# A change to a kernel

A Trainium2 kernel in raw Bass for eight cores. Each change is traced through the code before it is run; then its result is given, and at the end why.

## The inputs

From the reference program:

~~~python
kernel_name = 'mk_seq_preln_d1_jaxref_r4_98ef9d'
_drawn_inputs = setup_inputs
def setup_inputs(seed: int=0):
    np.random.seed(seed)
    _w = jnp.asarray
    def _L0_attn_setup():
        import jax, jax.numpy as jnp
        import numpy as np
        D_MODEL = 256
        NUM_HEADS = 16
        key = jax.random.key(seed)
        ks = jax.random.split(key, 5)
        x = jax.random.normal(ks[0], (1, 1024, D_MODEL), dtype=jnp.float32)
        scale = 0.02
        wq = jax.random.normal(ks[1], (D_MODEL, D_MODEL), dtype=jnp.float32) * scale
        wk = jax.random.normal(ks[2], (D_MODEL, D_MODEL), dtype=jnp.float32) * scale
        wv = jax.random.normal(ks[3], (D_MODEL, D_MODEL), dtype=jnp.float32) * scale
        wo = jax.random.normal(ks[4], (D_MODEL, D_MODEL), dtype=jnp.float32) * scale
        return {'x': x, 'wq': wq, 'wk': wk, 'wv': wv, 'wo': wo}
    _L0_attn_in = _L0_attn_setup()
    def _L0_ffn_setup():
        import jax, jax.numpy as jnp
        import numpy as np
        DIM = 256
        def _reference_tuple_inner(x, W_r, W_k, W_v, mu_r, mu_k):
            B, T, C = x.shape
            x_prev = jnp.concatenate([jnp.zeros((B, 1, C), x.dtype), x[:, :-1, :]], axis=1)
            xr = mu_r * x + (1.0 - mu_r) * x_prev
            xk = mu_k * x + (1.0 - mu_k) * x_prev
            r = jax.nn.sigmoid(jnp.einsum('btc,dc->btd', xr, W_r))
            k = jnp.einsum('btc,dc->btd', xk, W_k)
            k_act = jnp.square(jax.nn.relu(k))
            out = r * jnp.einsum('btc,dc->btd', k_act, W_v)
            new_state = x[:, -1, :]
            return (out, new_state)
        key = jax.random.key(seed)
        ks = jax.random.split(key, 6)
        B, T, C = (8, 512, DIM)
        x = jax.random.normal(ks[0], (B, T, C), dtype=jnp.float32)
        s = 1.0 / np.sqrt(C)
        W_r = jax.random.uniform(ks[1], (C, C), jnp.float32, -s, s)
        W_k = jax.random.uniform(ks[2], (C, C), jnp.float32, -s, s)
        W_v = jax.random.uniform(ks[3], (C, C), jnp.float32, -s, s)
        mu_r = jax.random.uniform(ks[4], (C,), jnp.float32)
        mu_k = jax.random.uniform(ks[5], (C,), jnp.float32)
        return {'x': x, 'W_r': W_r, 'W_k': W_k, 'W_v': W_v, 'mu_r': mu_r, 'mu_k': mu_k}
    _L0_ffn_in = _L0_ffn_setup()
    _d = {'L0_attn_x': _L0_attn_in['x'], 'L0_attn_wq': _L0_attn_in['wq'], 'L0_attn_wk': _L0_attn_in['wk'], 'L0_attn_wv': _L0_attn_in['wv'], 'L0_attn_wo': _L0_attn_in['wo'], 'L0_ffn_W_r': _L0_ffn_in['W_r'], 'L0_ffn_W_k': _L0_ffn_in['W_k'], 'L0_ffn_W_v': _L0_ffn_in['W_v'], 'L0_ffn_mu_r': _L0_ffn_in['mu_r'], 'L0_ffn_mu_k': _L0_ffn_in['mu_k']}
    _x0 = _d['L0_attn_x']
    _d['L0_attn_x'] = jax.random.normal(jax.random.fold_in(jax.random.key(seed), 1), (1, 4096, 256), dtype=_x0.dtype)
    del _x0
    return _d
def setup_inputs(seed=0):
    import zlib
    import numpy as np
    out = dict(_drawn_inputs(seed))
    spreads = {}
    factors = {'L0_attn_wq': 8.0,
     'L0_attn_wk': 8.0,
     'L0_attn_wv': 8.0,
     'L0_attn_wo': 8.0,
     'L0_ffn_W_r': 11.889,
     'L0_ffn_mu_r': 35.788,
     'L0_ffn_W_k': 2.727,
     'L0_ffn_mu_k': 4.516}
    for name, (base, spread) in spreads.items():
        noise = np.random.default_rng([zlib.crc32(name.encode()), seed]).standard_normal(out[name].shape)
        drawn = base * np.exp(spread * noise) if base else spread * noise
        out[name] = jnp.asarray(drawn.astype(out[name].dtype))
    for name, factor in factors.items():
        out[name] = (out[name] * factor).astype(out[name].dtype)
    return out
~~~

## The kernel

This version passes the check below. Parts that the changes do not touch are left out, as marked.

~~~python
from contextlib import ExitStack
import numpy as np
import concourse.bass as bass
from concourse import mybir
ALU = mybir.AluOpType
ACT = mybir.ActivationFunctionType
AXX = mybir.AxisListType.X
F32 = mybir.dt.float32
F16 = mybir.dt.float16
P = 128
S, D, H = 4096, 256, 16
CORES = 8
DK = D // H
NC = D // P
T = 512
NT = S // T
TB = T // P
KB = S // P
MINI_RUN = P // CORES
BANDS = 8
BAND = (S - P) // BANDS
RUN = BAND // CORES
SLOTS = BANDS + 1
RC = RUN + 1
MC = MINI_RUN + 1
MAIN = BANDS * RC
Q = MAIN + MC
UT = 4
TQ = MAIN // UT
GROUPS = 4
GH = H // GROUPS
PAIRS = H // 2
PARTS = 3
KR = PARTS * DK
KX = KR + SLOTS
KM = KX + 2
VW = DK + 1
VB = H * VW
EPS = 1e-5
TINY = 1e-30
BIG = 2.0 ** 15
K_SCALE = 2.0 ** 8
Q_SCALE = 2.0 ** 10
SCORE_BANKS = 4
RING = 3
PSLOTS = 6
LAG = 1
AHEAD_START, AHEAD_LENGTH = 0.9, 0.86
TURN_AT = 0.4
RSLOTS = 2
PART_CHUNKS = [("q",), (0,), (1, 2), (3, 4), (5, 6), (7,)]
RUN_KEYS = [P + BAND * (r + 1) for r in range(BANDS)]
RUN_CHUNKS = [-(-k // T) for k in RUN_KEYS]
SLOT_BLOCKS = [-(-(P + BAND * i) // P) for i in range(SLOTS)]
def own_block(i):
    return 4 * i - 3
def first_slot(kb):
    return min(i for i in range(1, SLOTS) if kb < SLOT_BLOCKS[i])
def make_blocks():
    blocks = []
    for kb in range(KB):
        i0 = first_slot(kb)
        n = MAIN - RC * (i0 - 1)
        if blocks and blocks[-1][1] == i0 and (len(blocks[-1][0]) + 1) * n <= T:
            blocks[-1][0].append(kb)
        else:
            blocks.append(([kb], i0, n))
    return blocks
BLOCKS = make_blocks()
SMALL = T // 2
MAXIMA = 2 * (BANDS + 1)
LOWEST = -3e38
def max_steps(g, c):
    steps = []
    for r in range(BANDS):
        if c < RUN_CHUNKS[r]:
            steps += [("max", g, r, c, a) for a in ((2,) if RUN_KEYS[r] - T * c <= SMALL else (0, 1))]
    return steps
def spread(first, second):
    out, done = [], 0
    for n, step in enumerate(first):
        out.append(step)
        upto = (n + 1) * len(second) // len(first)
        out += second[done:upto]
        done = upto
    return out + second[done:]
def make_plan():
    values = [("value", j, half) for j in range(NT) for half in range(2)]
    def part_steps(p):
        steps = []
        for j in PART_CHUNKS[p]:
            for oc in range(2):
                steps += [("project", j, oc)] + ([("project_mini", oc)] if j == "q" else [])
            steps += [("split", j)]
        return steps + [("bands", p)]
    def chunk_maxima(*chunks):
        return [step for c in chunks for step in max_steps(0, c)]
# ... lines 98 to 112 left out
    first = chunk_maxima(3, 4)
# ... lines 114 to 120 left out
    last = len(BLOCKS) - 1
    for g in range(GROUPS):
        at = float(g)
        for b, (kbs, _, n) in enumerate(BLOCKS):
# ... lines 125 to 157 left out
WORK = ("wturn", "beta", "project", "project_mini", "value", "max", "mini_max", "turn_max", "mini_pv", "ctx_turn",
        "ctx_turn_mini", "back", "back_mini", "attn_early", "attn", "turn2", "up", "gate", "down")
CONTEXT_PARTS = [(0, slice(0, P), 2), (1, slice(0, P // 2), 3), (1, slice(P // 2, P), 4)]
def tiles_of(t):
    return ([(2 * t, TQ), (2 * t + 1, TQ)], 2 * TQ * t, 2 * TQ) if t < 2 else ([(UT, MC)], MAIN, MC)
def attention_mix(nc, a):
    plan = make_plan()
    number, count, unit_of, units, score_unit, score_steps = {}, {}, {}, [], {}, []
    for step in plan:
# ... lines 167 to 178 left out
    bank_of, before, last_in, before_scores = [], [], {}, []
    first_score, last_score = plan.index(score_steps[0]), plan.index(("ctx_out", GROUPS - 1))
    for u, step in enumerate(units):
# ... lines 182 to 188 left out
    def dram(name, shape, dt):
        return nc.dram_tensor(name, shape, dt, kind="Internal").ap()
# ... lines 191 to 194 left out
    with ExitStack() as ctx:
        def sb(name, shape, dt=F32):
            return ctx.enter_context(nc.sbuf_tensor(name, shape, dt))
        def psum(name, shape):
            return ctx.enter_context(nc.psum_tensor(name, shape, F32))
        def sem(name):
            return ctx.enter_context(nc.semaphore(name))
        keys = sb("keys", [P, PAIRS, S], F16)
        queries = sb("queries", [P, PAIRS, BANDS, 2, RC], F16)
        queries_mini = sb("queries_mini", [P, PAIRS, 2, MC], F16)
        values = sb("values", [P, KB * VB + 32 - VW])
        x_in = values[:, 0:NT * TB * D].rearrange("p (j k c) -> p j k c", j=NT, k=TB)
# ... lines 207 to 214 left out
        def mix_tensor(shape):
            size = int(np.prod(shape))
            first = taken[0]
            taken[0] += size
            assert taken[0] <= NT * NC * T
            return shared[:, first:first + size].rearrange("p (a b) -> p a b", a=shape[0])
# ... lines 221 to 235 left out
        wT = {name: sb(name + "T", [P, NC, D]) for name in ("wk", "wq", "wv")}
# ... lines 237 to 242 left out
        eye = sb("eye", [P, P])
        eye_h = sb("eye_h", [P, P], F16)
        ones = sb("ones", [P, P])
        tri = sb("tri", [RUN, 2, RC], F16)
        tri_mini = sb("tri_mini", [MINI_RUN, 2, MC], F16)
        eye_big = sb("eye_big", [RUN, P], F16)
        halo_flags = sb("halo_flags", [P, MC])
        bn = sb("bn", [P, UT + 1, 6])
        mean_var = sb("mean_var", [P, UT + 1, 2])
# ... lines 252 to 258 left out
        norms = sb("norms", [P, NC])
        beta_sq = sb("beta_sq", [P, 1])
        q_factor = sb("q_factor", [P, NC])
        row_max = sb("row_max", [2 * RC, 2, 2 * BANDS, NT])
        recip = sb("recip", [P, UT + 1, GH])
        neg_max = sb("neg_max", [2 * RC, 2, MAXIMA])
        max_parts = sb("max_parts", [2 * RC, 2, 2, MAXIMA], F16)
        max_turned = sb("max_turned", [2 * MAXIMA, 2, 2 * RC], F16)
        ve2 = sb("ve2", [P, 2, UT + 1])
        mv2 = sb("mv2", [P, UT + 1, 2])
        mix_old = mixed[:, 0:2 * NC * (Q + 2)].rearrange("p (m c t) -> p m c t", m=2, c=NC)
# ... lines 270 to 272 left out
        consts_loaded = sem("consts_loaded")
# ... lines 274 to 276 left out
        ones_ready = sem("ones_ready")
        zeros_ready = sem("zeros_ready")
# ... lines 279 to 290 left out
        pow_ready = sem("pow_ready")
# ... lines 292 to 305 left out
        max_done = sem("max_done")
# ... lines 307 to 309 left out
        m_mini_loaded = [sem(f"m_mini_loaded{g}") for g in range(GROUPS)]
        m_loaded = [sem(f"m_loaded{g}") for g in range(GROUPS)]
# ... lines 312 to 342 left out
        def wait_released(eng, step):
            eng.wait_ge(released_by[step[0]], number[step] + 1)
        mixed_through = [sum(step[0] == "turn2" and step[1] <= t for step in plan) for t in range(3)]
        def old_start(t):
            return MAIN + 1 if t == 2 else tiles_of(t)[1]
        def columns_of(which):
            return MAIN if which == "q" else T
        def by_run(rows, e):
            return rows.rearrange("k a r e q -> k (a r) e q")[:, :, e]
        def halves(which):
            if which == "q":
                return q_hi, q_lo
            return tuple(half[:, part_of[which] % 2, :, split_span(which)] for half in (hi, lo))
        def free_parts(eng, which):
            part = part_of[which]
            if which == PART_CHUNKS[part][0] and part - 2 > part_of["q"]:
                wait_bands(eng, PART_CHUNKS[part - 2][0])
        def split_span(which):
            first = T * PART_CHUNKS[part_of[which]].index(which)
            return slice(first, first + (Q if which == "q" else T))
        def put_band(eng, part, band, source):
            span = slice(T * PART_CHUNKS[part][0], T * (PART_CHUNKS[part][-1] + 1))
            for oc in range(2):
                for e in range(2):
                    first = 64 * e + DK * band
                    eng.dma_start(keys[first:first + DK, PAIRS // 2 * oc:PAIRS // 2 * (oc + 1), span],
                                  source[64 * e:64 * e + 64, part % 2, oc, 0:span.stop - span.start])\
                        .then_inc((low_placed if source is lo else high_placed)[part], 16)
        def wait_bands(eng, which):
            if which in ("q", "q_mini"):
                eng.wait_ge(q_placed[which == "q_mini"], 16 * 2 * PARTS)
            else:
                eng.wait_ge(high_placed[part_of[which]], 16 * 8)
                eng.wait_ge(low_placed[part_of[which]], 16 * 4)
        def pair(g, e_or_a):
            return PAIRS // 2 * (g // 2) + 2 * (g % 2) + e_or_a
        max_through = {g: max(number[s] for s in plan if s[0] == "max" and s[1] == g) + 1 for g in range(GROUPS)}
        block = ctx.enter_context(nc.Block())
        @block.sync
        def _(sp):
            for step in plan:
# ... lines 384 to 401 left out
                        .then_inc(rows_placed[part], 16)
                elif kind == "rows_load":
                    e = step[1]
                    sp.wait_ge(zeros_ready, 4)
                    rows, fill = slice(64 * e + KR, 64 * e + 64), 64 - KR
                    sp.dma_start(keys[rows, :, 0:T], a["key_rows"][:, 0:T].unsqueeze(1).broadcast_to([fill, PAIRS, T]))\
                        .then_inc(rows_loaded, 16)
                    sp.dma_start(by_run(queries[rows], e), a["query_rows"].rearrange("k a (r q) -> k (a r) q", q=RC))\
                        .then_inc(rows_loaded, 16)
                    sp.dma_start(queries_mini[rows, :, e], a["query_rows_mini"]).then_inc(rows_loaded, 16)
                elif kind == "rstd":
                    part = step[1]
                    chunk = PART_CHUNKS[part]
                    sp.wait_ge(rstd_ready, part + 1)
                    if part == part_of["q"]:
                        sp.dma_start(rstd_q[0:MAIN].rearrange("(u p) -> p u", p=TQ), rstd[0:TQ, KB:KB + UT],
                                     allow_slow_non_contiguous=True).then_inc(rstd_stored[part], 16)
                        sp.dma_start(rstd_q[MAIN:Q].unsqueeze(1), rstd[0:MC, KB + UT:KB + UT + 1]).then_inc(rstd_stored[part], 16)
                    else:
                        sp.dma_start(rstd_k[T * chunk[0]:T * (chunk[-1] + 1)].rearrange("(k p) -> p k", p=P),
                                     rstd[:, TB * chunk[0]:TB * (chunk[-1] + 1)],
                                     allow_slow_non_contiguous=True).then_inc(rstd_stored[part], 16)
                elif kind == "rstd_load":
                    part = step[1]
# ... lines 426 to 443 left out
                elif kind == "q_load":
                    _, n, mini = step
                    sp.wait_ge(q_stored[n][mini], 16 * 2)
                    for band in ((0, 2), (1,))[n]:
                        for e in range(2):
                            rows = slice(64 * e + DK * band, 64 * e + DK * (band + 1))
                            if mini:
                                sp.dma_start(queries_mini[rows, :, e], q_parts_mini[n, e]).then_inc(q_placed[1], 16)
                            else:
                                sp.dma_start(by_run(queries[rows], e),
                                             q_parts[n, e].rearrange("d a (r q) -> d (a r) q", q=RC)).then_inc(q_placed[0], 16)
                elif kind == "bands":
                    part = step[1]
# ... lines 457 to 464 left out
                elif kind == "m_load":
# ... lines 466 to 468 left out
                    for e in range(2):
                        for part in range(2):
                            row, first = 64 * e + KX + part, MAXIMA * part
                            sp.dma_start(by_run(queries[row:row + 1, pairs], e),
                                         max_turned[first:first + 2 * BANDS, g % 2, RC * e:RC * (e + 1)])\
                                .then_inc(m_loaded[g], 16)
                    for e in range(2):
                        for part in range(2):
                            row, first = 64 * e + KX + part, MAXIMA * part
                            sp.dma_start(queries_mini[row:row + 1, pairs, e],
                                         max_turned[first + 2 * BANDS:first + MAXIMA, g % 2, MC * e:MC * (e + 1)])\
                                .then_inc(m_mini_loaded[g], 16)
                elif kind == "out":
                    t = step[1]
# ... lines 483 to 490 left out
        def _(pool):
            nc.gpsimd.memset(half_minus[:], -0.5).then_inc(ones_ready, 1)
            nc.gpsimd.memset(pow_by[:, 0:2], -0.5).then_inc(ones_ready, 1)
            nc.gpsimd.memset(pow_by[:, 2:4], 0.5).then_inc(ones_ready, 1)
            nc.gpsimd.memset(pow_by[:, 4:5], -0.5).then_inc(ones_ready, 1)
            nc.gpsimd.memset(pow_by[:, 5:6], 0.5).then_inc(ones_ready, 1)
            nc.gpsimd.memset(ones[:], 1.0).then_inc(ones_ready, 1)
            nc.gpsimd.memset(max_parts[:], 0.0).then_inc(ones_ready, 1)
            pool.wait_ge(ones_ready, 7)
            nc.gpsimd.memset(by_run(queries[64:128], 0), 0.0).then_inc(zeros_ready, 1)
            nc.gpsimd.memset(queries_mini[64:128, :, 0], 0.0).then_inc(zeros_ready, 1)
            pool.wait_ge(zeros_ready, 2)
            for step in plan:
                kind = step[0]
                if step == ("wstat", "wk"):
                    pool.wait_ge(pow_in_ready, 1)
                    nc.gpsimd.tensor_tensor(pow_out[:, 0:4], pow_in[:, 0:4], pow_by[:, 0:4], ALU.pow)\
                        .then_inc(pow_ready, 1)
                    pool.wait_ge(pow_ready, 1)
                    nc.gpsimd.memset(by_run(queries[0:64], 1), 0.0).then_inc(zeros_ready, 1)
                    nc.gpsimd.memset(queries_mini[0:64, :, 1], 0.0).then_inc(zeros_ready, 1)
                    pool.wait_ge(zeros_ready, 4)
                elif kind == "beta":
                    pool.wait_ge(pow_in_ready, 2)
                    nc.gpsimd.tensor_tensor(pow_out[:, 4:6], pow_in[:, 4:6], pow_by[:, 4:6], ALU.pow)\
                        .then_inc(pow_ready, 1)
                elif kind == "ones":
                    j = step[1]
                    pool.wait_ge(stats_ready, number["stats", min(j + 1, NT - 1)] + 1)
                    chunk = values[:, TB * VB * j:TB * VB * (j + 1)].rearrange("p (n v) -> p n v", v=VW)
                    last = nc.gpsimd.memset(chunk[:, :, DK:VW], 1.0)
# ... lines 522 to 524 left out
                elif kind == "rstd":
                    part = step[1]
                    chunk = PART_CHUNKS[part]
                    pool.wait_ge(stats_ready, number["stats", chunk[-1]] + 1)
                    if part == part_of["q"]:
                        spans = [(TQ, KB, KB + UT), (MC, KB + UT, KB + UT + 1)]
# ... lines 531 to 536 left out
                elif kind == "split":
                    n, w = number[step], Q if step[1] == "q" else T
                    pool.wait_ge(hi_ready, n + 1)
                    free_parts(pool, step[1])
                    high, low = halves(step[1])
                    nc.gpsimd.tensor_tensor(low, product[:, n % 2, :, 0:w], high, ALU.subtract).then_inc(lo_ready, 1)
                elif kind == "bands":
                    part = step[1]
                    if part != part_of["q"]:
                        pool.wait_ge(lo_ready, split_through[part])
                        put_band(pool, part, PARTS - 1, lo)
                elif kind == "stats2":
                    t = step[1]
                    tiles, _, _ = tiles_of(t)
                    i0, p = tiles[0]
                    pool.wait_ge(var2_ready, t + 1)
                    nc.gpsimd.tensor_tensor(ve2[0:p, 1, i0:i0 + len(tiles)], ve2[0:p, 0, i0:i0 + len(tiles)],
                                            half_minus[0:p, 0:len(tiles)], ALU.pow).then_inc(rstd2_ready, 1)
                elif step == ("ctx_turn", GROUPS - 1):
                    pool.wait_ge(values_done, count["pv"])
                    nc.gpsimd.memset(mix_old[:, :, :, 0:1], 0.0)
                    nc.gpsimd.memset(mix_old[:, :, :, MAIN + 1:MAIN + 2], 0.0).then_inc(old_zero, 1)
        @block.scalar
        def _(act):
            act.dma_start(eye[:], a["eye"]).then_inc(eye_loaded, 16)
            act.dma_start(eye_h[:], a["eye_h"]).then_inc(consts_loaded, 16)
            for x in range(2):
                act.dma_start(tri[:, x], a["tri"]).then_inc(consts_loaded, 16)
                act.dma_start(tri_mini[:, x], a["tri"][0:MINI_RUN, 0:MC]).then_inc(consts_loaded, 16)
            act.dma_start(eye_big[:], a["eye_big"]).then_inc(consts_loaded, 16)
            act.dma_start(halo_flags[:], a["halo_flags"]).then_inc(consts_loaded, 16)
            act.dma_start(mu[:, 0], a["mu_k"]).then_inc(consts_loaded, 16)
            act.dma_start(mu[:, 1], a["mu_r"]).then_inc(consts_loaded, 16)
            for step in plan:
                kind = step[0]
# ... lines 572 to 574 left out
                if kind == "wturn":
                    act.wait_ge(work_ready, u + 1)
                    nc.scalar.copy(wT[step[1]][:].rearrange("p c o -> p (c o)"), bank).then_inc(wT_ready, 1)
                elif kind == "value":
                    _, j, half = step
# ... lines 580 to 588 left out
                elif kind == "split":
# ... lines 590 to 593 left out
                    free_parts(act, step[1])
                    nc.scalar.copy(halves(step[1])[0], product[:, n % 2, :, 0:w]).then_inc(hi_ready, 1)
                elif kind == "turn_max":
                    g = step[1]
                    act.wait_ge(work_ready, u + 1)
                    if g >= 2:
                        act.wait_ge(m_loaded[g - 2], 16 * 4)
                        act.wait_ge(m_mini_loaded[g - 2], 16 * 4)
                    nc.scalar.copy(max_turned[:, g % 2], bank[0:2 * MAXIMA].bitcast(F16)[:, 0:2 * RC])\
                        .then_inc(max_turned_ready, 1)
                elif kind == "score":
                    _, g, b, h = step
                    s = number[step]
                    w = 2 * MC if b < 0 else len(BLOCKS[b][0]) * BLOCKS[b][2]
                    if s == 0:
                        act.wait_ge(pow_ready, 2)
                    act.wait_ge(scores_ready, s + 1)
                    if s >= PSLOTS:
# ... lines 612 to 618 left out
                elif kind == "mini_pv":
                    g = step[1]
                    act.wait_ge(work_ready, u + 1)
                    if g >= 2:
                        act.wait_ge(work_ready, unit_of["ctx_turn_mini", g - 2] + 1)
                    nc.scalar.copy(ctx_sb_mini[:, g % 2], bank[:, 0:MC]).then_inc(ctx_mini_ready, 1)
                elif kind == "ctx_out":
                    g = step[1]
                    act.wait_ge(values_done, number["pv", g, len(BLOCKS) - 1] + 1)
                    if g:
                        act.wait_ge(work_ready, unit_of["ctx_turn", g - 1] + 1)
                    nc.scalar.copy(ctx_sb[:], ctx_ps[:, 0:MAIN]).then_inc(ctx_ready, 1)
                elif step == ("back", 2):
                    c, rows, _ = CONTEXT_PARTS[step[1]]
                    act.wait_ge(work_ready, u + 1)
                    act.wait_ge(back_ready, 2)
                    nc.scalar.copy(ctxT[rows, c, 0:MAIN], bank[rows, 0:MAIN]).then_inc(back_ready, 1)
                elif step == ("back_mini", 2):
                    c, rows, _ = CONTEXT_PARTS[step[1]]
                    act.wait_ge(work_ready, u + 1)
                    act.wait_ge(back_mini_ready, 2)
                    nc.scalar.copy(ctxT[rows, c, MAIN:Q], bank[rows, 0:MC]).then_inc(back_mini_ready, 1)
                elif kind == "mix":
                    t = step[1]
# ... lines 643 to 671 left out
        def _(dve):
            chain = [0]
            def link(ins):
                chain[0] += 1
                ins.then_inc(dve_chain, 1)
                dve.wait_ge(dve_chain, chain[0])
            def statistics(tiles, mv):
                for i, p, src in tiles:
                    last = nc.vector.bn_stats(bn[0:p, i], src)
                link(last)
                for i, p, src in tiles:
                    last = nc.vector.bn_aggr(mv[0:p, i], bn[0:p, i])
                link(last)
            nc.vector.memset(row_max[:], LOWEST).then_inc(lowest_ready, 1)
            for step in plan:
# ... lines 687 to 709 left out
                elif kind == "wscale":
# ... lines 711 to 713 left out
                    if name == "wq":
                        dve.wait_ge(pow_ready, 2)
                        link(nc.vector.tensor_scalar(q_factor[:], pow_out[:, 2:4], pow_out[:, 4:5], None, ALU.mult))
                    for k in range(NC):
# ... lines 718 to 751 left out
                                            rstd_row[:, part_of["q"] % RSLOTS, MAIN:Q], ALU.mult)\
                        .then_inc(product_mini_ready, 1)
                elif kind == "max":
                    _, g, r, c, x = step
                    w = min(T, RUN_KEYS[r] - T * c)
                    dve.wait_ge(work_ready, u + 1)
                    if number[step] == 0:
                        dve.wait_ge(lowest_ready, 1)
                    if g >= 2 and r == 0 and c == 0 and x == 0:
                        dve.wait_ge(max_parts_ready, g - 1)
                    if x < 2:
                        nc.vector.reduce_max(row_max[:, g % 2, BANDS * x + r, c:c + 1], bank[0:2 * RC, 0:w], AXX)\
                            .then_inc(max_done, 1)
                    else:
                        dst = row_max[:, g % 2].rearrange("p (a r) c -> p a r c", a=2)[:, :, r, c]
                        nc.vector.reduce_max(dst, bank[0:2 * RC].rearrange("p (a k) -> p a k", a=2)[:, :, 0:w], AXX)\
                            .then_inc(max_done, 1)
                elif kind == "mini_max":
                    g = step[1]
                    dve.wait_ge(work_ready, u + 1)
# ... lines 772 to 776 left out
                elif kind == "negmax":
                    g = step[1]
                    dve.wait_ge(max_done, max_through[g])
                    dve.wait_ge(mini_max_done, g + 1)
                    if g == 0:
                        dve.wait_ge(ones_ready, 7)
                    if g >= 2:
                        dve.wait_ge(max_turned_ready, g - 1)
                    link(nc.vector.tensor_reduce(neg_max[:, g % 2, 0:2 * BANDS], row_max[:, g % 2], AXX, ALU.max,
                                                 negate=True))
                    spans = [(2 * RC, slice(0, 2 * BANDS)), (2 * MC, slice(2 * BANDS, MAXIMA))]
                    for p, cols in spans:
                        last = nc.vector.tensor_scalar(max_parts[0:p, g % 2, 0, cols], neg_max[0:p, g % 2, cols], 1 / BIG,
                                                       None, ALU.mult)
# ... lines 791 to 808 left out
                elif kind == "back" and step[1] < 2:
                    c, rows, _ = CONTEXT_PARTS[step[1]]
                    dve.wait_ge(work_ready, u + 1)
                    nc.vector.tensor_copy(ctxT[rows, c, 0:MAIN], bank[rows, 0:MAIN]).then_inc(back_ready, 1)
                elif kind == "back_mini" and step[1] < 2:
                    c, rows, _ = CONTEXT_PARTS[step[1]]
                    dve.wait_ge(work_ready, u + 1)
                    nc.vector.tensor_copy(ctxT[rows, c, MAIN:Q], bank[rows, 0:MC]).then_inc(back_mini_ready, 1)
                elif kind in ("attn_early", "attn"):
                    t = step[1]
                    tiles, _, _ = tiles_of(t)
                    i0, p = tiles[0]
                    n = len(tiles)
                    if step == ("attn_early", 0):
                        dve.wait_ge(v_ready, count["value"])
                        dve.wait_ge(consts_loaded, 16 * 9)
                        nc.vector.tensor_scalar(one_minus_mu[:], mu[:], -1.0, 1.0, ALU.mult, ALU.add)
                    dve.wait_ge(work_ready, u + 1)
                    before_it = xq if kind == "attn_early" else x2
# ... lines 828 to 884 left out
        def _(pe):
            def own_bank(u):
                if u == first_late:
                    pe.wait_ge(probs_ready, count["score"])
                if before[u] is not None:
                    wait_released(pe, before[u])
                return banks[:, bank_of[u]]
            def masked(dst, left, right):
                return nc.tensor.matmul(dst, left, right, start=False, stop=True)
            for step in plan:
                kind = step[0]
                u = unit_of.get(step)
# ... lines 897 to 936 left out
                                                    start=(c == 0), stop=(c == NC - 1))
                    last.then_inc(work_ready, 1)
                elif kind == "max":
                    _, g, r, c, h = step
                    w = min(T, RUN_KEYS[r] - T * c)
                    if number[step] == 0:
                        pe.wait_ge(rows_loaded, 16 * 6)
                        pe.wait_ge(zeros_ready, 4)
                        pe.wait_ge(consts_loaded, 16 * 9)
                    wait_bands(pe, "q")
                    wait_bands(pe, c)
                    if c:
                        pe.wait_ge(rows_placed[part_of[c]], 16 * 2)
                    bank = own_bank(u)
                    own = P * own_block(r + 1) - T * c
                    for n, x in enumerate((0, 1) if h == 2 else (h,)):
                        dst = bank[0:2 * RC, SMALL * n:SMALL * n + w]
                        last = nc.tensor.matmul(dst, queries[:, pair(g, x), r].rearrange("p e q -> p (e q)"),
                                                keys[:, pair(g, x), T * c:T * c + w], start=True, stop=not 0 <= own < w)
                        if 0 <= own < w:
                            last = masked(dst[:, own:own + RUN], tri[:].rearrange("k e q -> k (e q)"), eye_big[:, 0:RUN])
                    last.then_inc(work_ready, 1)
                elif kind == "mini_max":
                    g = step[1]
# ... lines 961 to 968 left out
                elif kind == "turn_max":
                    g = step[1]
                    pe.wait_ge(max_parts_ready, g + 1)
                    nc.tensor.transpose(own_bank(u)[0:2 * MAXIMA].bitcast(F16)[:, 0:2 * RC],
                                        max_parts[:, g % 2].rearrange("p r m -> p (r m)"), eye_h[0:2 * RC, 0:2 * RC])\
                        .then_inc(work_ready, 1)
                elif kind == "score":
                    _, g, b, h = step
                    s = number[step]
                    pe.wait_ge(m_mini_loaded[g] if b < 0 else m_loaded[g], 16 * 4)
                    if s >= 2:
                        pe.wait_ge(probs_ready, s - 1)
                    else:
# ... lines 982 to 984 left out
                    if b < 0:
                        for x in range(2):
                            for e in range(2):
                                dst = out[:, e, MC * x:MC * (x + 1)]
                                nc.tensor.matmul(dst, keys[:, pair(g, x), 0:P], queries_mini[:, pair(g, x), e], start=True,
                                                 stop=False)
                                last = masked(dst, eye_big[0:MINI_RUN], tri[0:MINI_RUN, 0, 0:MC])
                    else:
                        kbs, i0, n = BLOCKS[b]
                        for k, kb in enumerate(kbs):
                            for e in range(2):
                                last = nc.tensor.matmul(out[:, e, n * k:n * (k + 1)],
                                                        keys[:, pair(g, h), P * kb:P * (kb + 1)],
                                                        queries[:, pair(g, h), i0 - 1:BANDS, e], start=True,
                                                        stop=(kb != own_block(i0)))
                            if kb == own_block(i0):
                                for e in range(2):
                                    last = masked(out[:, e, n * k:n * k + RC], eye_big[:], tri[:, 0])
                    last.then_inc(scores_ready, 1)
                elif kind == "mini_pv":
                    g = step[1]
# ... lines 1006 to 1017 left out
                elif kind == "pv":
                    _, g, b = step
                    kbs, _, n = BLOCKS[b]
                    first = score_unit[g, b, 0]
                    pe.wait_ge(probs_ready, first + 2)
                    if b == 0 and g:
                        pe.wait_ge(ctx_ready, g)
# ... lines 1025 to 1101 left out
def key_order(core):
    order, band_of, run_of = [], [], []
    for band in range(SLOTS):
        start, size, run = (0, P, MINI_RUN) if band == 0 else (P + BAND * (band - 1), BAND, RUN)
        own = list(range(start + run * core, start + run * (core + 1)))
        others = [t for t in range(start, start + size) if t not in own]
        before = 0 if band == 0 else P * own_block(band) - start
        tokens = others[:before] + own + others[before:]
        order += tokens
        band_of += [band] * size
        run_of += [(t - start) // run for t in tokens]
    return np.array(order), np.array(band_of), np.array(run_of)
def kernel(L0_attn_x, L0_attn_wq, L0_attn_wk, L0_attn_wv, L0_attn_wo, L0_ffn_W_r, L0_ffn_W_k, L0_ffn_W_v,
# ... lines 1115 to 1120 left out
    rows = [DK * (2 * (PAIRS // 2 * oc + q) + e) + d
            for oc in range(2) for e in range(2) for d in range(DK) for q in range(PAIRS // 2)]
# ... lines 1123 to 1129 left out
    shared["eye"] = np.eye(P, dtype=np.float32)
    shared["eye_h"] = np.eye(P, dtype=np.float16)
    shared["eye_big"] = (BIG * np.eye(RUN, P)).astype(np.float16)
    tri = np.where(np.arange(RUN)[:, None] > np.arange(RC)[None] - 1, -BIG, 0.0).astype(np.float16)
    shared["tri"] = tri
    query_rows = np.zeros((64 - KR, Q), np.float16)
    query_rows[0, MAIN:] = BIG
    for i in range(1, SLOTS):
        query_rows[i, RC * (i - 1):RC * i] = BIG
    query_rows = np.repeat(query_rows[:, None], PAIRS, axis=1)
# ... lines 1140 to 1142 left out
    for core in range(CORES):
# ... lines 1144 to 1170 left out
    args = {name: nc.dram_tensor(f"core_{name}", v.shape, mybir.dt.from_np(v.dtype), kind="ExternalInput").ap()
            for name, v in in_maps[0].items()}
    args["out"] = nc.dram_tensor("out", (TQ, UT, D), F32, kind="ExternalOutput").ap()
    args["out_mini"] = nc.dram_tensor("out_mini", (MC, D), F32, kind="ExternalOutput").ap()
# ... lines 1175 to 1185 left out
~~~

## The check

Each version is built for the chip and then run in the instruction-level simulator with its race detector on. The run must end, and the outputs must be finite and agree with the reference within bounds. A version can fail by a data race, a semaphore race, a deadlock, NaN or inf, wrong values, a read of memory that it has not written, or a refusal by the build. The simulator fills memory that was never written with NaN and refuses most reads of bytes that still belong to an earlier tile.

## Change 1, to the kernel above

~~~diff
--- before.py
+++ after.py
@@ -22,6 +22,7 @@
 RUN = BAND // CORES
 SLOTS = BANDS + 1
 RC = RUN + 1
+RS = 64
 MC = MINI_RUN + 1
 MAIN = BANDS * RC
 Q = MAIN + MC
@@ -67,14 +68,13 @@
             blocks.append(([kb], i0, n))
     return blocks
 BLOCKS = make_blocks()
-SMALL = T // 2
 MAXIMA = 2 * (BANDS + 1)
 LOWEST = -3e38
 def max_steps(g, c):
     steps = []
     for r in range(BANDS):
         if c < RUN_CHUNKS[r]:
-            steps += [("max", g, r, c, a) for a in ((2,) if RUN_KEYS[r] - T * c <= SMALL else (0, 1))]
+            steps += [("max", g, r, c, e) for e in range(2)]
     return steps
 def spread(first, second):
     out, done = [], 0
@@ -200,7 +200,7 @@
         def sem(name):
             return ctx.enter_context(nc.semaphore(name))
         keys = sb("keys", [P, PAIRS, S], F16)
-        queries = sb("queries", [P, PAIRS, BANDS, 2, RC], F16)
+        queries = sb("queries", [P, PAIRS, BANDS, RS], F16)
         queries_mini = sb("queries_mini", [P, PAIRS, 2, MC], F16)
         values = sb("values", [P, KB * VB + 32 - VW])
         x_in = values[:, 0:NT * TB * D].rearrange("p (j k c) -> p j k c", j=NT, k=TB)
@@ -243,9 +243,9 @@
         eye = sb("eye", [P, P])
         eye_h = sb("eye_h", [P, P], F16)
         ones = sb("ones", [P, P])
-        tri = sb("tri", [RUN, 2, RC], F16)
+        tri = sb("tri", [P, RS], F16)
         tri_mini = sb("tri_mini", [MINI_RUN, 2, MC], F16)
-        eye_big = sb("eye_big", [RUN, P], F16)
+        eye_big = sb("eye_big", [P, P], F16)
         halo_flags = sb("halo_flags", [P, MC])
         bn = sb("bn", [P, UT + 1, 6])
         mean_var = sb("mean_var", [P, UT + 1, 2])
@@ -259,11 +259,11 @@
         norms = sb("norms", [P, NC])
         beta_sq = sb("beta_sq", [P, 1])
         q_factor = sb("q_factor", [P, NC])
-        row_max = sb("row_max", [2 * RC, 2, 2 * BANDS, NT])
+        row_max = sb("row_max", [P, 2, 2 * BANDS, NT])
         recip = sb("recip", [P, UT + 1, GH])
-        neg_max = sb("neg_max", [2 * RC, 2, MAXIMA])
-        max_parts = sb("max_parts", [2 * RC, 2, 2, MAXIMA], F16)
-        max_turned = sb("max_turned", [2 * MAXIMA, 2, 2 * RC], F16)
+        neg_max = sb("neg_max", [P, 2, MAXIMA])
+        max_parts = sb("max_parts", [P, 2, 2, MAXIMA], F16)
+        max_turned = sb("max_turned", [2 * MAXIMA, 2, P], F16)
         ve2 = sb("ve2", [P, 2, UT + 1])
         mv2 = sb("mv2", [P, UT + 1, 2])
         mix_old = mixed[:, 0:2 * NC * (Q + 2)].rearrange("p (m c t) -> p m c t", m=2, c=NC)
@@ -347,8 +347,10 @@
             return MAIN + 1 if t == 2 else tiles_of(t)[1]
         def columns_of(which):
             return MAIN if which == "q" else T
-        def by_run(rows, e):
-            return rows.rearrange("k a r e q -> k (a r) e q")[:, :, e]
+        def head_rows(e):
+            return slice(64 * e, 64 * e + 64)
+        def by_run(rows):
+            return rows.rearrange("k a r q -> k (a r) q")[:, :, 0:RC]
         def halves(which):
             if which == "q":
                 return q_hi, q_lo
@@ -402,11 +404,11 @@
                         .then_inc(rows_placed[part], 16)
                 elif kind == "rows_load":
                     e = step[1]
-                    sp.wait_ge(zeros_ready, 4)
+                    sp.wait_ge(zeros_ready, 3)
                     rows, fill = slice(64 * e + KR, 64 * e + 64), 64 - KR
                     sp.dma_start(keys[rows, :, 0:T], a["key_rows"][:, 0:T].unsqueeze(1).broadcast_to([fill, PAIRS, T]))\
                         .then_inc(rows_loaded, 16)
-                    sp.dma_start(by_run(queries[rows], e), a["query_rows"].rearrange("k a (r q) -> k (a r) q", q=RC))\
+                    sp.dma_start(by_run(queries[rows]), a["query_rows"].rearrange("k a (r q) -> k (a r) q", q=RC))\
                         .then_inc(rows_loaded, 16)
                     sp.dma_start(queries_mini[rows, :, e], a["query_rows_mini"]).then_inc(rows_loaded, 16)
                 elif kind == "rstd":
@@ -450,7 +452,7 @@
                             if mini:
                                 sp.dma_start(queries_mini[rows, :, e], q_parts_mini[n, e]).then_inc(q_placed[1], 16)
                             else:
-                                sp.dma_start(by_run(queries[rows], e),
+                                sp.dma_start(by_run(queries[rows]),
                                              q_parts[n, e].rearrange("d a (r q) -> d (a r) q", q=RC)).then_inc(q_placed[0], 16)
                 elif kind == "bands":
                     part = step[1]
@@ -469,9 +471,10 @@
                     for e in range(2):
                         for part in range(2):
                             row, first = 64 * e + KX + part, MAXIMA * part
-                            sp.dma_start(by_run(queries[row:row + 1, pairs], e),
-                                         max_turned[first:first + 2 * BANDS, g % 2, RC * e:RC * (e + 1)])\
-                                .then_inc(m_loaded[g], 16)
+                            for x in range(2):
+                                sp.dma_start(queries[row:row + 1, pair(g, x), :, 0:RC],
+                                             max_turned[first + BANDS * e:first + BANDS * (e + 1), g % 2, RS * x:RS * x + RC])\
+                                    .then_inc(m_loaded[g], 16)
                     for e in range(2):
                         for part in range(2):
                             row, first = 64 * e + KX + part, MAXIMA * part
@@ -497,19 +500,17 @@
             nc.gpsimd.memset(ones[:], 1.0).then_inc(ones_ready, 1)
             nc.gpsimd.memset(max_parts[:], 0.0).then_inc(ones_ready, 1)
             pool.wait_ge(ones_ready, 7)
-            nc.gpsimd.memset(by_run(queries[64:128], 0), 0.0).then_inc(zeros_ready, 1)
+            nc.gpsimd.memset(queries[:, :, :, RC:RS], 0.0).then_inc(zeros_ready, 1)
+            pool.wait_ge(zeros_ready, 1)
             nc.gpsimd.memset(queries_mini[64:128, :, 0], 0.0).then_inc(zeros_ready, 1)
-            pool.wait_ge(zeros_ready, 2)
+            nc.gpsimd.memset(queries_mini[0:64, :, 1], 0.0).then_inc(zeros_ready, 1)
+            pool.wait_ge(zeros_ready, 3)
             for step in plan:
                 kind = step[0]
                 if step == ("wstat", "wk"):
                     pool.wait_ge(pow_in_ready, 1)
                     nc.gpsimd.tensor_tensor(pow_out[:, 0:4], pow_in[:, 0:4], pow_by[:, 0:4], ALU.pow)\
                         .then_inc(pow_ready, 1)
-                    pool.wait_ge(pow_ready, 1)
-                    nc.gpsimd.memset(by_run(queries[0:64], 1), 0.0).then_inc(zeros_ready, 1)
-                    nc.gpsimd.memset(queries_mini[0:64, :, 1], 0.0).then_inc(zeros_ready, 1)
-                    pool.wait_ge(zeros_ready, 4)
                 elif kind == "beta":
                     pool.wait_ge(pow_in_ready, 2)
                     nc.gpsimd.tensor_tensor(pow_out[:, 4:6], pow_in[:, 4:6], pow_by[:, 4:6], ALU.pow)\
@@ -560,10 +561,10 @@
         def _(act):
             act.dma_start(eye[:], a["eye"]).then_inc(eye_loaded, 16)
             act.dma_start(eye_h[:], a["eye_h"]).then_inc(consts_loaded, 16)
-            for x in range(2):
-                act.dma_start(tri[:, x], a["tri"]).then_inc(consts_loaded, 16)
-                act.dma_start(tri_mini[:, x], a["tri"][0:MINI_RUN, 0:MC]).then_inc(consts_loaded, 16)
-            act.dma_start(eye_big[:], a["eye_big"]).then_inc(consts_loaded, 16)
+            for e in range(2):
+                act.dma_start(tri[64 * e:64 * e + RUN], a["tri"]).then_inc(consts_loaded, 16)
+                act.dma_start(eye_big[64 * e:64 * e + RUN], a["eye_big"]).then_inc(consts_loaded, 16)
+                act.dma_start(tri_mini[:, e], a["tri"][0:MINI_RUN, 0:MC]).then_inc(consts_loaded, 16)
             act.dma_start(halo_flags[:], a["halo_flags"]).then_inc(consts_loaded, 16)
             act.dma_start(mu[:, 0], a["mu_k"]).then_inc(consts_loaded, 16)
             act.dma_start(mu[:, 1], a["mu_r"]).then_inc(consts_loaded, 16)
@@ -597,9 +598,9 @@
                     g = step[1]
                     act.wait_ge(work_ready, u + 1)
                     if g >= 2:
-                        act.wait_ge(m_loaded[g - 2], 16 * 4)
+                        act.wait_ge(m_loaded[g - 2], 16 * 8)
                         act.wait_ge(m_mini_loaded[g - 2], 16 * 4)
-                    nc.scalar.copy(max_turned[:, g % 2], bank[0:2 * MAXIMA].bitcast(F16)[:, 0:2 * RC])\
+                    nc.scalar.copy(max_turned[:, g % 2], bank[0:2 * MAXIMA].bitcast(F16)[:, 0:P])\
                         .then_inc(max_turned_ready, 1)
                 elif kind == "score":
                     _, g, b, h = step
@@ -752,20 +753,14 @@
                                             rstd_row[:, part_of["q"] % RSLOTS, MAIN:Q], ALU.mult)\
                         .then_inc(product_mini_ready, 1)
                 elif kind == "max":
-                    _, g, r, c, x = step
+                    _, g, r, c, e = step
                     w = min(T, RUN_KEYS[r] - T * c)
                     dve.wait_ge(work_ready, u + 1)
                     if number[step] == 0:
                         dve.wait_ge(lowest_ready, 1)
-                    if g >= 2 and r == 0 and c == 0 and x == 0:
+                    if g >= 2 and r == 0 and c == 0 and e == 0:
                         dve.wait_ge(max_parts_ready, g - 1)
-                    if x < 2:
-                        nc.vector.reduce_max(row_max[:, g % 2, BANDS * x + r, c:c + 1], bank[0:2 * RC, 0:w], AXX)\
-                            .then_inc(max_done, 1)
-                    else:
-                        dst = row_max[:, g % 2].rearrange("p (a r) c -> p a r c", a=2)[:, :, r, c]
-                        nc.vector.reduce_max(dst, bank[0:2 * RC].rearrange("p (a k) -> p a k", a=2)[:, :, 0:w], AXX)\
-                            .then_inc(max_done, 1)
+                    nc.vector.reduce_max(row_max[:, g % 2, BANDS * e + r, c:c + 1], bank[:, 0:w], AXX).then_inc(max_done, 1)
                 elif kind == "mini_max":
                     g = step[1]
                     dve.wait_ge(work_ready, u + 1)
@@ -784,7 +779,7 @@
                         dve.wait_ge(max_turned_ready, g - 1)
                     link(nc.vector.tensor_reduce(neg_max[:, g % 2, 0:2 * BANDS], row_max[:, g % 2], AXX, ALU.max,
                                                  negate=True))
-                    spans = [(2 * RC, slice(0, 2 * BANDS)), (2 * MC, slice(2 * BANDS, MAXIMA))]
+                    spans = [(P, slice(0, 2 * BANDS)), (2 * MC, slice(2 * BANDS, MAXIMA))]
                     for p, cols in spans:
                         last = nc.vector.tensor_scalar(max_parts[0:p, g % 2, 0, cols], neg_max[0:p, g % 2, cols], 1 / BIG,
                                                        None, ALU.mult)
@@ -821,7 +816,7 @@
                     n = len(tiles)
                     if step == ("attn_early", 0):
                         dve.wait_ge(v_ready, count["value"])
-                        dve.wait_ge(consts_loaded, 16 * 9)
+                        dve.wait_ge(consts_loaded, 16 * 10)
                         nc.vector.tensor_scalar(one_minus_mu[:], mu[:], -1.0, 1.0, ALU.mult, ALU.add)
                     dve.wait_ge(work_ready, u + 1)
                     before_it = xq if kind == "attn_early" else x2
@@ -889,8 +884,8 @@
                 if before[u] is not None:
                     wait_released(pe, before[u])
                 return banks[:, bank_of[u]]
-            def masked(dst, left, right):
-                return nc.tensor.matmul(dst, left, right, start=False, stop=True)
+            def masked(dst, left, right, tile_position=None):
+                return nc.tensor.matmul(dst, left, right, start=False, stop=True, tile_position=tile_position)
             for step in plan:
                 kind = step[0]
                 u = unit_of.get(step)
@@ -937,24 +932,26 @@
                                                     start=(c == 0), stop=(c == NC - 1))
                     last.then_inc(work_ready, 1)
                 elif kind == "max":
-                    _, g, r, c, h = step
+                    _, g, r, c, e = step
                     w = min(T, RUN_KEYS[r] - T * c)
                     if number[step] == 0:
                         pe.wait_ge(rows_loaded, 16 * 6)
-                        pe.wait_ge(zeros_ready, 4)
-                        pe.wait_ge(consts_loaded, 16 * 9)
+                        pe.wait_ge(zeros_ready, 3)
+                        pe.wait_ge(consts_loaded, 16 * 10)
                     wait_bands(pe, "q")
                     wait_bands(pe, c)
                     if c:
                         pe.wait_ge(rows_placed[part_of[c]], 16 * 2)
                     bank = own_bank(u)
                     own = P * own_block(r + 1) - T * c
-                    for n, x in enumerate((0, 1) if h == 2 else (h,)):
-                        dst = bank[0:2 * RC, SMALL * n:SMALL * n + w]
-                        last = nc.tensor.matmul(dst, queries[:, pair(g, x), r].rearrange("p e q -> p (e q)"),
-                                                keys[:, pair(g, x), T * c:T * c + w], start=True, stop=not 0 <= own < w)
-                        if 0 <= own < w:
-                            last = masked(dst[:, own:own + RUN], tri[:].rearrange("k e q -> k (e q)"), eye_big[:, 0:RUN])
+                    for x in range(2):
+                        last = nc.tensor.matmul(bank[head_rows(x), 0:w], queries[head_rows(e), pair(g, x), r],
+                                                keys[head_rows(e), pair(g, x), T * c:T * c + w], start=True,
+                                                stop=not 0 <= own < w, tile_position=(64 * e, 64 * x))
+                    if 0 <= own < w:
+                        for x in range(2):
+                            last = masked(bank[head_rows(x), own:own + RUN], tri[64 * e:64 * e + RUN],
+                                          eye_big[64 * e:64 * e + RUN, 0:RUN], (64 * e, 64 * x))
                     last.then_inc(work_ready, 1)
                 elif kind == "mini_max":
                     g = step[1]
@@ -969,13 +966,13 @@
                 elif kind == "turn_max":
                     g = step[1]
                     pe.wait_ge(max_parts_ready, g + 1)
-                    nc.tensor.transpose(own_bank(u)[0:2 * MAXIMA].bitcast(F16)[:, 0:2 * RC],
-                                        max_parts[:, g % 2].rearrange("p r m -> p (r m)"), eye_h[0:2 * RC, 0:2 * RC])\
+                    nc.tensor.transpose(own_bank(u)[0:2 * MAXIMA].bitcast(F16)[:, 0:P],
+                                        max_parts[:, g % 2].rearrange("p r m -> p (r m)"), eye_h[:])\
                         .then_inc(work_ready, 1)
                 elif kind == "score":
                     _, g, b, h = step
                     s = number[step]
-                    pe.wait_ge(m_mini_loaded[g] if b < 0 else m_loaded[g], 16 * 4)
+                    pe.wait_ge(m_mini_loaded[g] if b < 0 else m_loaded[g], 16 * (4 if b < 0 else 8))
                     if s >= 2:
                         pe.wait_ge(probs_ready, s - 1)
                     else:
@@ -988,18 +985,19 @@
                                 dst = out[:, e, MC * x:MC * (x + 1)]
                                 nc.tensor.matmul(dst, keys[:, pair(g, x), 0:P], queries_mini[:, pair(g, x), e], start=True,
                                                  stop=False)
-                                last = masked(dst, eye_big[0:MINI_RUN], tri[0:MINI_RUN, 0, 0:MC])
+                                last = masked(dst, eye_big[0:MINI_RUN], tri[0:MINI_RUN, 0:MC])
                     else:
                         kbs, i0, n = BLOCKS[b]
                         for k, kb in enumerate(kbs):
                             for e in range(2):
                                 last = nc.tensor.matmul(out[:, e, n * k:n * (k + 1)],
-                                                        keys[:, pair(g, h), P * kb:P * (kb + 1)],
-                                                        queries[:, pair(g, h), i0 - 1:BANDS, e], start=True,
-                                                        stop=(kb != own_block(i0)))
+                                                        keys[head_rows(e), pair(g, h), P * kb:P * (kb + 1)],
+                                                        queries[head_rows(e), pair(g, h), i0 - 1:BANDS, 0:RC], start=True,
+                                                        stop=(kb != own_block(i0)), tile_position=(64 * e, 0))
                             if kb == own_block(i0):
                                 for e in range(2):
-                                    last = masked(out[:, e, n * k:n * k + RC], eye_big[:], tri[:, 0])
+                                    last = masked(out[:, e, n * k:n * k + RC], eye_big[64 * e:64 * e + RUN],
+                                                  tri[64 * e:64 * e + RUN, 0:RC], (64 * e, 0))
                     last.then_inc(scores_ready, 1)
                 elif kind == "mini_pv":
                     g = step[1]
@@ -1130,7 +1128,7 @@
     shared["eye"] = np.eye(P, dtype=np.float32)
     shared["eye_h"] = np.eye(P, dtype=np.float16)
     shared["eye_big"] = (BIG * np.eye(RUN, P)).astype(np.float16)
-    tri = np.where(np.arange(RUN)[:, None] > np.arange(RC)[None] - 1, -BIG, 0.0).astype(np.float16)
+    tri = np.where(np.arange(RUN)[:, None] > np.arange(RS)[None] - 1, -BIG, 0.0).astype(np.float16)
     shared["tri"] = tri
     query_rows = np.zeros((64 - KR, Q), np.float16)
     query_rows[0, MAIN:] = BIG
~~~

### Trace

1. Hunks in order.
   - `RS = 64` is added and `SMALL` removed. `max_steps` gives two steps `e` per (r, c).
   - `queries` becomes [P, 8, 8, 64]. `tri`, `eye_big`, `row_max`, `neg_max` and `max_parts` get P partitions, and `max_turned` gets P columns.
   - `by_run` loses `e`, and `head_rows` is new.
   - `rows_load`, `q_load` and `m_load` get new destinations. `m_loaded` now takes more increments.
   - Pool memsets: `zeros_ready` goes 4 to 3, and a `pow_ready` wait is removed.
   - ACT: constants are loaded twice (`consts_loaded`), and the `turn_max` copy is widened.
   - DVE: a single `reduce_max`, and the first span is P.
   - PE: `masked` takes `tile_position`; max and score matmuls work on 64-row halves; the transpose is 128 wide. The host `tri` gets RS columns.

2. Sizes. BAND = 496, RUN = 62, RC = 63, MC = 17, MAIN = 504, KR = 48, KX = 57. `queries` drops from 8·8·2·63·2 = 16128 to 8·8·64·2 = 8192 bytes a partition. The other tensors grow by a few bytes each, or only in partitions, so space shrinks.

3. Are all bytes of `queries` written before PE reads them? For one half, `q_load` writes rows 0..47, columns 0:63. `rows_load` writes rows 48..63, columns 0:63 (`fill` = 16). `memset(queries[:, :, :, RC:RS])` writes column 63 in all 128 partitions. The first max step waits `rows_loaded` 96, `zeros_ready` 3 and `q_placed`. Every element is covered, and memset and DMA bytes are disjoint. In `by_run` the merge (a r) has strides 512 and 64, and 8·64 = 512, so it is uniform.

4. `zeros_ready`: memset 1 gives 1, Pool waits 1, then two `queries_mini` memsets give 3, and Pool waits 3. SP and PE wait 3, and no printed wait asks for 4. The two mini memsets write different partition halves, so the lack of order between Q7 cores does not touch them. The removed `pool.wait_ge(pow_ready, 1)` stood before memsets that moved away. The next pow writes `pow_out[:, 4:6]`, disjoint from 0:4.

5. `consts_loaded`: eye_h 1, loop 2·3 = 6, halo 1, mu 2, total 10. PE and DVE wait 16·10. Are the gaps in `tri` and `eye_big` read? Rows 62, 63, 126 and 127 are unwritten. Masks read `64 * e:64 * e + RUN`, i.e. 0..61 and 64..125, and the mini mask reads 0..15. The gaps stay unread. The DRAM tensor is (62, 64), equal to the destination; `tri_mini` takes its first 17 columns. Pad column 63 holds k > 62, never true for k ≤ 61, so 0.

6. Max steps on PE, e = 0, r = 0, c = 0: w = 512, own = 128. Matmul x = 0 goes to bank rows 0..63, x = 1 to rows 64..127, positions (0, 0) and (0, 64). Does the second start spoil the first group? The Trainium skill (PSUM — Partial Sum Buffer) says a first matmul clears bits only over its bank and the quadrants it writes. x = 0 has quadrants 0 and 1, x = 1 quadrants 2 and 3, so the later masks add in both. For e = 1, positions are (64, 0) and (64, 64), with K rows starting at 64 in both operands. Within one step the row tile is constant; the next step has another unit and `own_bank` waits for the earlier reader. Middle, r = 3, c = 2: own = 128·13 − 1024 = 640 ≥ 512, no mask, `stop=True`. Last, r = 7, c = 7: w = 512, own = 128·29 − 3584 = 128, masked. At r = 0, c = 1, w = 112 and own = −384, no mask.

7. Is dropping the other head's rows exact? Formerly a head's column had zeros in the opposite 64 rows, added by memset. Contracting only `head_rows(e)` of keys and queries gives the same sum, since both halves carry their own rows 48..63.

8. DVE reads `bank[:, 0:w]`, all 128 partitions written by two matmuls. The increment sits on the last one, and the Trainium skill (TensorE: Matmul & The Clock Gate) states that matmuls finish in program order, so it covers both. Pad partitions 63 and 127 hold 0, finite. `row_max` is preset on P partitions. Steps per group are 2·43 = 86, one `max_done` each; `max_through` is computed from the plan.

9. Does the max reach the right query? Partition 64x + q, column 8e + r. `negmax` fills `max_parts` columns 0:16 for P partitions; mini columns 16:18 for 34 partitions, the rest zero from the memset. The transpose gives `max_turned[first + 8e + r, g % 2, 64x + q]`. `m_load` takes rows `first + BANDS * e` onward, columns `RS * x` to +63, into row 64e + KX + part, pair x: matching. Mini still reads columns 17e of rows 16:18, its old (e q) layout. Source [8, 63] and destination [1, 8, 63] have 504 elements each.

10. `m_loaded`: 2·2·2 = 8 DMAs, 128. PE score waits 16·8, ACT waits 16·8 before overwriting the `max_turned` slot; mini stays at 4. The full sum is awaited, so no partial count decides.

11. The transpose reads 128 partitions by 36 columns with a 128×128 identity; output [36, 128] f16 has even runs and fits a bank. ACT copies 0:P into [36, 128].

12. Score: can the two row tiles meet in one PSUM bank? The PSUM page warns that row tiles in one bank collide. `out` is defined in lines left out. Widths reach 504 fp32 per e, SCORE_BANKS = 4 and two scores are in flight (`probs_ready, s - 1`): two banks per score, one for each e. Hence e = 0 and e = 1 sit in different banks, and every write to one bank within a score uses one row tile, its mask (64e, 0) included. Block kb = 1, i0 = 1: n = 504, moving operand [64, 8, 63] = 504, out 504; the mask adds to columns 0:63 with K = 62 after the latest start there. Last slot, i0 = 8: n = 63, one run. Several kbs per block: each start clears bits only, earlier columns' data stays, and each mask follows its own start.

13. Left out: parts of make_plan, `mini_max` and any alias of `queries`. No printed line uses the old layout or the removed name `SMALL`. How the builder handles `tile_position=None` in the mini mask is not printed; it reads as the default.

14. Weighing: counts, layouts and initialised bytes all agree. The riskiest new access is the pair of score matmuls in different row tiles, closed by `out[:, e, n * k:n * (k + 1)]` placing each e in its own bank. The remaining doubt is in unseen lines and `tile_position` acceptance. A pass is forecast.

Verdict before the run: it passes the check (chance of passing: 83 in 100).

### Result

The version passed the check. It also gave the right result on a Trainium2 chip.

## Why change 1 passed

A near version failed with a data race:

~~~text
RaceCondition: Serialization hazard (Pool instruction with Q7 core 4 writing SBUF partitions 64-79 then Pool instruction with Q7 core 0 writing SBUF partitions 64-79): the earlier instruction is Pool instruction #12 and engine Pool is only synchronized with Pool instructions through #11 when the current instruction issues; two Q7 cores both reading, or both writing, the same 16 SBUF partitions at the same time can corrupt data and hang the Pool engine (seen on trn2 hardware). Make the Pool engine wait for the earlier instruction's completion before it issues the current one.
Earlier instruction:
[cut]
~~~

From that version to this one:

~~~diff
--- before.py
+++ after.py
@@ -502,4 +502,5 @@
             pool.wait_ge(ones_ready, 7)
             nc.gpsimd.memset(queries[:, :, :, RC:RS], 0.0).then_inc(zeros_ready, 1)
+            pool.wait_ge(zeros_ready, 1)
             nc.gpsimd.memset(queries_mini[64:128, :, 0], 0.0).then_inc(zeros_ready, 1)
             nc.gpsimd.memset(queries_mini[0:64, :, 1], 0.0).then_inc(zeros_ready, 1)
~~~

The easiest place to break was the first zeroing on Pool. `nc.gpsimd.memset(queries[:, :, :, RC:RS], 0.0)` starts at partition 0, so Q7 core 4 writes partitions 64 to 79. The next memset, `queries_mini[64:128, :, 0]`, starts at partition 64, so core 0 writes those same partitions. The tensors differ, but the partitions are shared.

The rule comes from the message and the settled fact that cores are counted from the operand's start partition: two cores writing the same 16 partitions at once can corrupt data and hang Pool. The GPSIMD page adds that consecutive Pool instructions are no barrier between cores. `pool.wait_ge(zeros_ready, 1)` makes Pool wait for the first memset. The near version lacks only that line, and its message names cores 4 and 0 on partitions 64-79.

The two mini memsets need no wait between them: cores 0 to 3 write 64 to 127 in one and 0 to 63 in the other. Before the change, both early memsets started at 64, so the core map matched, and `pool.wait_ge(zeros_ready, 2)` and `pool.wait_ge(pow_ready, 1)` came before the later work.

The new layout also holds: `queries` is fully written, `consts_loaded` reaches 16·10, and `m_loaded` reaches 16·8.

The trace in hindsight. The forecast was right, but the trace did not name the closest risk. Step 4 records "Pool waits 1" as a count and checks only the two mini memsets. It never compares the start-0 `queries` memset with the start-64 mini memset.

Step 2 is false: "The other tensors grow by a few bytes each, or only in partitions". `tri` shrinks from 2·63·2 = 252 to 64·2 = 128 bytes a partition.

Step 12, and step 14 which leans on it, inferred a separate bank for each `e`, although the definition of `out` is left out. The passes settle acceptance of `tile_position`, and the chip's right result supports the score layout without showing the bank assignment. Steps 3, 5, 8, 9 and 10 recount correctly.

To carry over. When a Pool memset is changed to start at another partition, map the Q7 cores of it and its unwaited neighbours from each operand's start partition, and look for two different cores on the same 16 partitions even when the tensors differ.
